# Parameter-token attention, layer norm, then a ternary-weight convolutional feed-forward block

A Trainium2 kernel in raw Bass for eight cores, and a series of changes to it. Each change is traced through the code, then its result is given.

The kernel first runs passes over 512-token blocks: TensorE multiplies `KT` with `xT_sb` into `pB`, ScalarE applies Gelu, `mm2` multiplies the result with `V_sb`, and `ln1` normalizes each 128-row tile, stores it to `y_sc` and quantizes it for `yqT_sc`. Between these steps `wstep` averages the absolute weights, then writes ternary weights to `w1T_sc` and `w2T_sc`. A second loop over windows runs `m3`, the three taps, Silu, a maximum per token, a requantization and the second matmul, and the last norm writes `out_hbm`. Each compute instruction and DMA printed here is recorded by `O` on one engine's stream, with the semaphore counts it waits for, if any, and at most one to raise. The tokens kept in `last`, `fr`, `ms_free`, `z_free` and similar tables are what order reuse of a buffer.

## The inputs

The reference program's inputs, by name, type and shape, before any split over the cores:

~~~text
L0_attn_inputs: float32 [16, 2048, 1024]
L0_attn_key_param_tokens: float32 [4096, 1024]
L0_attn_value_param_tokens: float32 [4096, 1024]
L0_ffn_w1: float32 [4096, 1024]
L0_ffn_conv_w: float32 [4096, 1, 3]
L0_ffn_conv_b: float32 [4096]
L0_ffn_w2: float32 [1024, 4096]
~~~

## The kernel

This version passes the check below. Parts that the changes do not touch are left out, as marked.

~~~python
import contextlib
import numpy as np
import concourse.bass as bass
import concourse.mybir as mybir
from concourse.ap import AP
from concourse.bass_utils import run_bass_kernel_spmd
F32 = mybir.dt.float32
BF16 = mybir.dt.bfloat16
I32 = mybir.dt.int32
I16 = mybir.dt.int16
I8 = mybir.dt.int8
F8 = mybir.dt.float8e4
AF = mybir.ActivationFunctionType
ALU = mybir.AluOpType
AX = mybir.AxisListType
ENGINES = ("sync", "gpsimd", "vector", "scalar", "tensor")
MAGIC = 12582912.0
def W(*items):
    out = []
    for it in items:
        if it is None:
            continue
        if isinstance(it, tuple) and it and all(
                sub is None or isinstance(sub, tuple) for sub in it):
            for sub in it:
                if sub is not None and sub[1] > 0:
                    out.append(sub)
            continue
        s, v = it
        if v > 0:
            out.append((s, v))
    return tuple(out)
TRUNCATE_AT = None
class Sched:
    def __init__(self):
        self.streams = {e: [] for e in ENGINES}
        self.cnt = {}
        self.seq = 0
        self.sections = {}
    def mark(self, name):
        self.sections[name] = (self.seq, dict(self.cnt))
    def n(self, sem):
        return self.cnt.get(sem, 0)
    def cur(self, sem):
        return (sem, self.cnt.get(sem, 0))
    def op(self, eng, emit, waits=(), inc=None, inc_n=1):
        if inc is not None:
            self.cnt[inc] = self.cnt.get(inc, 0) + inc_n
        co = {}
        for s, v in waits:
            if co.get(s, -1) < v:
                co[s] = v
        self.streams[eng].append(
            (tuple(co.items()), emit, (inc, inc_n) if inc else None, self.seq))
        self.seq += 1
        return (inc, self.cnt[inc]) if inc else None
    def barrier(self):
        f = W(*[(s, v) for s, v in self.cnt.items()])
        for e in ENGINES:
            self.streams[e].append((f, None, None, self.seq))
        self.seq += 1
# ... lines 62 to 85 left out
def build_core(D=1024, S=4096, H=4096, L=2048, Bc=2):
    TA = 512
    T = Bc * L
# ... lines 89 to 97 left out
    UW = 512
    NWT = 4
# ... lines 100 to 105 left out
    x_in = nc.dram_tensor("x", [T, D], F32, kind="ExternalInput").ap()
    xT_in = nc.dram_tensor("xT", [nA, 128, d8 * TA], F32, kind="ExternalInput").ap()
    kT_in = nc.dram_tensor("kT", [nKc, 128, d8 * kc_w], F32, kind="ExternalInput").ap()
    v_in = nc.dram_tensor("v", [128, s32 * D], F32, kind="ExternalInput").ap()
    w1T_in = nc.dram_tensor("w1T", [D, H], F32, kind="ExternalInput").ap()
    w2T_in = nc.dram_tensor("w2T", [H, D], F32, kind="ExternalInput").ap()
    cwb_in = nc.dram_tensor("cwb", [H, 4], F32, kind="ExternalInput").ap()
    out_hbm = nc.dram_tensor("out", [T, D], F32, kind="ExternalOutput").ap()
    y_sc = nc.dram_tensor("y_sc", [T, D], F32, kind="Internal").ap()
    yqT_sc = nc.dram_tensor("yqT_sc", [D, T], BF16, kind="Internal").ap()
    w1T_sc = nc.dram_tensor("w1T_sc", [D, H], F8, kind="Internal").ap()
    w2T_sc = nc.dram_tensor("w2T_sc", [H, D], F8, kind="Internal").ap()
    outer = contextlib.ExitStack()
    sbuf = lambda name, shape, dt=F32: outer.enter_context(nc.sbuf_tensor(name, shape, dt))
# ... lines 120 to 125 left out
    sems = {s: outer.enter_context(nc.semaphore(s)) for s in sem_names}
    sc = Sched()
    O = sc.op
    pA = outer.enter_context(nc.psum_tensor("pA", [128, 2048], F32))
    pB = outer.enter_context(nc.psum_tensor("pB", [128, 1536], F32))
    pC = pB[:, 1024:1536]
    pDf = outer.enter_context(nc.psum_tensor("pD", [128, 512], F32))
# ... lines 133 to 147 left out
    def ident_init(g, buf):
        return g.affine_select(out=buf[:], in_=buf[:], compare_op=ALU.not_equal,
                               fill=1.0, base=0, pattern=[[-1, 128]],
                               channel_multiplier=1)
    KT = R1.bitcast(BF16)
# ... lines 153 to 161 left out
    X = sbuf("X", [128, 4224], F32)
    Z = sbuf("Z", [128, 5120], F32)
# ... lines 164 to 207 left out
    def load_xT(i):
        return O("gpsimd", lambda g, i=i: g.dma_start(
            out=xT_sb[:], in_=xT_in[i]),
            W(last["xT"]), "qxT", 16)
# ... lines 212 to 219 left out
    xT_ok = load_xT(0)
    k_ok, v_ok = [], []
    for c in range(nKc):
        k_ok.append(O("gpsimd", lambda g, c=c: g.dma_start(
            out=KT[:, d8 * kc_w * c:d8 * kc_w * (c + 1)], in_=kT_in[c]),
            (), f"qk{c}", 16))
    O("gpsimd", lambda g: g.memset(identb[:], 0.0), (), "gp")
    O("gpsimd", lambda g: ident_init(g, identb), W(sc.cur("gp")), "gp")
    O("gpsimd", lambda g: g.memset(identf[:], 0.0), (), "gp")
    O("gpsimd", lambda g: ident_init(g, identf), W(sc.cur("gp")), "gp")
    for buf, val in ((ones_c, 1.0), (ones_sq, 1.0), (mhalf, -0.5)):
        O("gpsimd", lambda g, b=buf, v=val: g.memset(b[:], v), (), "gp")
    consts_ok = sc.cur("gp")
    for c in range(nVc):
        v_ok.append(O("gpsimd", lambda g, c=c: g.dma_start(
            out=V_sb[:, D * vc_n * c:D * vc_n * (c + 1)],
            in_=v_in[:, D * vc_n * c:D * vc_n * (c + 1)]),
            (), f"qv{c}", 16))
    x_ld = {}
    def load_x(n):
        b = n % 3
        x_ld[n] = O("gpsimd", lambda s, n=n, b=b: s.dma_start(
            out=z[b][:], in_=x_in[128 * n:128 * (n + 1), :]),
            W(z_free[b]), f"qx{b}", 16)
    units = ([(w1T_in, w1T_sc, r, cc, 0) for r in range(d8) for cc in range(H // UW)]
             + [(w2T_in, w2T_sc, r, cc, 1) for r in range(h32) for cc in range(D // UW)])
    nU = len(units)
    wst = {"ld": 0, "n": 0, "free": [None] * NWT, "qfree": [None] * 2, "scale_ok": None}
    w_ld = {}
    def issue_wload():
        u = wst["ld"]
        if u >= 2 * nU:
            return
        wst["ld"] += 1
        src, _, r, cc, _ = units[u % nU]
        b = u % NWT
        w_ld[u] = O("sync", lambda s, src=src, r=r, cc=cc, b=b: s.dma_start(
            out=wtmp[b][:], in_=src[128 * r:128 * (r + 1), UW * cc:UW * (cc + 1)]),
            W(wst["free"][b]), f"qg{b}", 16)
    sums_ok = [None, None]
    def mean_unit(u, on_act):
        b = u % NWT
        if on_act:
            O("scalar", lambda s: s.activation(
                wtmp[b][:], wtmp[b][:], AF.Abs, accum_out=wsum[:, u:u + 1]),
                W(w_ld.pop(u)), "ac")
            wst["free"][b] = sums_ok[0] = sc.cur("ac")
        else:
            O("vector", lambda v: v.reduce_sum(
                wsum[:, u:u + 1], wtmp[b][:], axis=AX.X, apply_absolute_value=True),
                W(w_ld.pop(u)), "ve")
            wst["free"][b] = sums_ok[1] = sc.cur("ve")
        issue_wload()
    def sums_total():
        O("vector", lambda v: v.reduce_sum(wtot[:, 0:1], wsum[:, 0:nU1], axis=AX.X),
          W(*sums_ok), "ve")
        O("vector", lambda v: v.reduce_sum(wtot[:, 1:2], wsum[:, nU1:nU1 + nU2], axis=AX.X),
          W(*sums_ok), "ve")
        wst["tot_ok"] = sc.cur("ve")
    def mean_finalize():
        O("tensor", lambda t: t.matmul(pC[:, 8:10], ones_sq[:], wtot[:],
                                       start=True, stop=True),
          W(wst["tot_ok"], consts_ok, last["pC"]), "pe")
        O("vector", lambda v: v.tensor_scalar(wtot[:], pC[:, 8:10], 1.0 / (H * D), 1e-5,
                                              ALU.mult, ALU.max), W(sc.cur("pe")), "ve")
        last["pC"] = sc.cur("ve")
        O("vector", lambda v: v.reciprocal(wsc[:], wtot[:]), W(sc.cur("ve")), "ve")
        wst["scale_ok"] = sc.cur("ve")
        O("vector", lambda v: v.reciprocal(mwv[:], wsc[:]), W(sc.cur("ve")), "ve")
        O("vector", lambda v: v.tensor_scalar(m2s_col[:], mwv[:, 1:2], 1.0 / 127.0, None,
                                              ALU.mult), W(sc.cur("ve")), "ve")
        wst["mw_ok"] = sc.cur("ve")
        wst["wq_col_ok"] = sc.cur("ve")
    def tern_unit(u):
        b, qb = u % NWT, u % 2
        _, dst, r, cc, col = units[u - nU]
        O("vector", lambda v, b=b, col=col: v.tensor_scalar(
            wqi[:], wtmp[b][:], wsc[:, col:col + 1], None, ALU.mult),
            W(w_ld.pop(u), wst["scale_ok"], sc.cur("ve")), "ve")
        O("vector", lambda v, qb=qb: v.tensor_scalar(
            wqb[qb][:], wqi[:], 1.0, -1.0, ALU.min, ALU.max, saturate=False),
            W(sc.cur("ve"), wst["qfree"][qb]), "ve")
        wst["free"][b] = sc.cur("ve")
        wst["qfree"][qb] = O("sync", lambda s, dst=dst, r=r, cc=cc, qb=qb: s.dma_start(
            out=dst[128 * r:128 * (r + 1), UW * cc:UW * (cc + 1)], in_=wqb[qb][:]),
            W(sc.cur("ve")), f"qs{qb}", 16)
        issue_wload()
    means = list(range(nU))
    terns = list(range(nU, 2 * nU))
    pause = []
    def wstep(n, on_act=False):
        for _ in range(n):
            if means:
                mean_unit(means.pop(0), on_act)
                if not means:
                    sums_total()
                    pause[:] = [None] * 3
            elif pause:
                pause.pop()
                if not pause:
                    mean_finalize()
            elif terns:
                tern_unit(terns.pop(0))
    def emit_yq(n, q_ok):
        b = n % 2
        for j in range(d8):
            O("tensor", lambda t, j=j, b=b: t.transpose(
                pD[:, 128 * j:128 * (j + 1)],
                yqb[b][:, 128 * j:128 * (j + 1)], identb[:]),
                W(q_ok, last["pD"], consts_ok) if j == 0 else (),
                "pe" if j == d8 - 1 else None)
        yqb_free[b] = sc.cur("pe")
        O("vector", lambda v, b=b: v.tensor_copy(yqT_sb[:], pD[:]),
          W(sc.cur("pe"), yqTs_free[0]), "ve")
        last["pD"] = sc.cur("ve")
        yqTs_free[0] = O("gpsimd", lambda s, n=n, b=b: s.dma_start(
            out=yqT_sc.rearrange("(j p) t -> p j t", p=128)[:, :, 128 * n:128 * (n + 1)],
            in_=yqT_sb[:].rearrange("p (j t) -> p j t", j=d8)),
            W(sc.cur("ve")), "qq0", 16)
        yqT_st[n] = yqTs_free[0]
    for n in range(3):
        load_x(n)
    wst["free"] = [v_ok[-1]] * NWT
    for _ in range(NWT):
        issue_wload()
    def kcol(ss, j):
        return d8 * kc_w * (128 * ss // kc_w) + kc_w * j + (128 * ss) % kc_w
    pend_yq = []
    put_off = []
    later = []
    def ln1(n, tt, zb, ps, banks, mm_ok, rl2_ok):
        t = {}
        def evac():
            O("vector", lambda v: v.scalar_tensor_tensor(
                z[zb][:], ps, rl2[:, tt:tt + 1], z[zb][:],
                ALU.mult, ALU.add), W(mm_ok, rl2_ok, x_ld.pop(n)), "ve")
            t["z"] = sc.cur("ve")
            for free, k in banks:
                free[k] = t["z"]
        def stats():
            for bb in range(nbn):
                O("vector", lambda v, bb=bb: v.bn_stats(
                    bnst[:, 6 * bb:6 * (bb + 1)], z[zb][:, 512 * bb:512 * (bb + 1)]),
                    W(t["z"]), "ve")
        def aggr():
            O("vector", lambda v: v.bn_aggr(mv[:], bnst[:]), W(sc.cur("ve")), "ve")
            O("vector", lambda v: v.tensor_scalar(ve1[:], mv[:, 1:2], 1e-5, None, ALU.add),
              W(sc.cur("ve")), "ve")
            t["mv"] = sc.cur("ve")
            t["rstd"] = O("gpsimd", lambda g: g.tensor_tensor(
                rstd[:], ve1[:], mhalf[:, 0:1], ALU.pow),
                W(sc.cur("ve"), consts_ok), "gp")
        def norm():
            O("vector", lambda v: v.tensor_scalar(
                z[zb][:], z[zb][:], mv[:, 0:1], rstd[:], ALU.subtract, ALU.mult),
                W(t["rstd"], t["z"], t["mv"]), "ve")
            t["y"] = sc.cur("ve")
            t["st"] = O("gpsimd", lambda s: s.dma_start(
                out=y_sc[128 * n:128 * (n + 1), :], in_=z[zb][:]),
                W(t["y"]), f"qy{zb}", 16)
            y_st[n] = t["st"]
        def maxabs():
            O("vector", lambda v: v.reduce_max(
                am[:, 0:1], z[zb][:], axis=AX.X, apply_absolute_value=True), W(t["y"]), "ve")
        def scales():
            O("vector", lambda v: v.tensor_scalar(am[:, 0:1], am[:, 0:1], 1e-5, None, ALU.max),
              W(sc.cur("ve")), "ve")
            am_ok = sc.cur("ve")
            O("vector", lambda v: v.reciprocal(am[:, 1:2], am[:, 0:1]), W(am_ok), "ve")
            O("vector", lambda v: v.tensor_scalar(
                ry_all[:, n:n + 1], am[:, 0:1], 1.0 / 127.0, None, ALU.mult),
                W(am_ok), "ve")
            O("vector", lambda v: v.tensor_scalar(am[:, 1:2], am[:, 1:2], 127.0, None, ALU.mult),
              W(sc.cur("ve")), "ve")
            t["am"] = sc.cur("ve")
        def quant1(hh):
            sl = slice(512 * hh, 512 * (hh + 1))
            O("vector", lambda v: v.tensor_scalar(
                qtmp[:], z[zb][:, sl], am[:, 1:2], MAGIC, ALU.mult, ALU.add),
                W(sc.cur("ve"), t["am"]), "ve")
            O("vector", lambda v: v.tensor_scalar(
                yqb[n % 2][:, sl], qtmp[:], MAGIC, None, ALU.subtract),
                W(sc.cur("ve"), yqb_free[n % 2]), "ve")
        def done():
            quant1(1)
            z_free[zb] = (t["st"], sc.cur("ve"))
            if n + 3 < nA * nT:
                load_x(n + 3)
            pend_yq.append((n, sc.cur("ve")))
        return [evac, stats, aggr, norm, maxabs, scales, lambda: quant1(0), done]
# ... lines 410 to 425 left out
    def mm2(dst, tt, h, k, free, sig=False):
        O("tensor", lambda t: t.matmul(
            dst, g_sb[:, k * TA + 128 * tt:k * TA + 128 * (tt + 1)],
            V_sb[:, k * D + dw * h:k * D + dw * (h + 1)],
            start=(k == 0), stop=(k == s32 - 1)),
            W(g_ok[k], v_ok[k // vc_n], free if k == 0 else None),
            "pe" if k == s32 - 1 or (sig and k % 2 == 1) else None)
# ... lines 433 to 447 left out
    D1_tok, add_tok = {}, {}
    got = {}
    def load_window(w):
        yq_ok[w] = O("sync", lambda s, w=w: s.dma_start(
            out=yqTw[:].rearrange("p (j t) -> p j t", j=d8),
            in_=yqT_sc.rearrange("(j p) t -> p j t", p=128)[:, :, TA * w:TA * (w + 1)]),
            W(fr["yqTw"], yqT_st[nT * w + nT - 1]), "qt", 16)
    def load_y(n):
        yl[n] = O("sync", lambda s, n=n: s.dma_start(
            out=yw[n % 2][:], in_=y_sc[128 * n:128 * (n + 1), :]),
            W(yw_free[n % 2], y_st[n]), f"ql{n % 2}", 16)
    def load_border(b):
        O("sync", lambda s: s.dma_start(
            out=yqh[:].rearrange("p (j e) -> p j e", j=d8)[:, :, 2 * b - 2:2 * b],
            in_=yqT_sc.rearrange("(j p) t -> p j t", p=128)[:, :, TA * b - 1:TA * b + 1]),
            W(yqT_st[nT * b]), "qh", 16)
    def load_cwb():
        return O("sync", lambda s: s.dma_start(
            out=cwb_sb[:].rearrange("p (c k) -> p c k", c=h32),
            in_=cwb_in.rearrange("(c p) k -> p c k", p=128)), W(v_ok[-1]), "qc", 16)
    cwb_ok = load_cwb()
    def load_ffn():
        fr["yqTw"] = last["xT"]
        load_window(0)
        w1v = W1T[:, 0:d8 * H].rearrange("p (j h) -> p j h", j=d8)
        w1s = w1T_sc.rearrange("(j p) h -> p j h", p=128)
        w_free = W(last["xT"], wst["qfree"][0], wst["qfree"][1])
        got["w1"] = [O("sync", lambda s, q=q: s.dma_start(
            out=w1v[:, :, H // 2 * q:H // 2 * (q + 1)],
            in_=w1s[:, :, H // 2 * q:H // 2 * (q + 1)]), w_free, ("qw1", "qw1b")[q], 16)
            for q in range(2)]
        for b in range(1, nW - 1):
            load_border(b)
    def diag_of(src, ready, buf):
        O("vector", lambda v: v.tensor_tensor(
            buf[:].rearrange("p (c t) -> p c t", c=nT),
            identf[:].unsqueeze(1).to_broadcast([128, nT, 128]),
            src.unsqueeze(2).to_broadcast([128, nT, 128]), ALU.mult),
            W(ready, fr["diag"], consts_ok, yqb_free[0]), "ve")
        return sc.cur("ve")
    def rows_to_all(dst_psum, free_tok, ready, buf):
        fr["diag"] = O("tensor", lambda t: t.matmul(dst_psum, ones_sq[:], buf[:],
                                                    start=True, stop=True),
                       W(ready, free_tok), "pe")
        return fr["diag"]
    def s_prep_a(w, buf):
        return diag_of(ryw[:, nT * w:nT * (w + 1)], got["ryw"], buf)
    def s_buf(w):
        return max(w - 1, 0) % 2
    def copy_s(w, ok):
        S_ok[w] = O("scalar", lambda s: s.activation(S_sb[s_buf(w)][:], pDf[:], AF.Copy),
                    W(ok, fr[f"S{s_buf(w)}"], yqTs_free[0] if w == 2 else None), "ac")
        last["pD"] = S_ok[w]
    def s_prep_b(w, ready, buf):
        copy_s(w, rows_to_all(pDf[:], last["pD"], ready, buf))
    def ffn_setup():
        old = W(last["acc"], wst["qfree"][0], wst["qfree"][1])
        O("vector", lambda v: v.memset(corr[:], 0.0), old, "ve")
        for i in range(3):
            O("vector", lambda v, i=i: v.memset(htr[i][:, 0:TA + 2:TA + 1], 0.0), old, "ve")
        got["zero"] = sc.cur("ve")
        scale_rows(0, nT)
        return s_prep_a(0, ca[2])
    def scale_rows(n0, n1):
        O("vector", lambda v: v.tensor_scalar(
            ryw[:, n0:n1], ry_all[:, n0:n1], mwv[:, 0:1], None, ALU.mult),
            W(wst["mw_ok"], sc.cur("ve")), "ve")
        got["ryw"] = sc.cur("ve")
# ... lines 516 to 533 left out
    def border_scales():
        O("tensor", lambda t: t.matmul(pDf[:, 0:nH], ones_sq[:], shd[:],
                                       start=True, stop=True),
          W(got["shd"], last["pD"]), "pe")
        O("vector", lambda v: v.tensor_copy(Sh[:], pDf[:, 0:nH]), W(sc.cur("pe")), "ve")
        last["pD"] = got["sh"] = sc.cur("ve")
    def border_mm(o):
        for c in range(8 * o, 8 * o + 8):
            for j in range(d8):
                O("tensor", lambda t, c=c, j=j: t.matmul(
                    pB[:, 1024 + nH * c:1024 + nH * (c + 1)],
                    W1T[:, j * H + 128 * c:j * H + 128 * (c + 1)],
                    yqh[:, j * nH:(j + 1) * nH], start=(j == 0), stop=(j == d8 - 1)),
                    W(got["yqh"], got["w1"][c // 16], ms_free[2]) if j == 0 else (),
                    "pe" if j == d8 - 1 else None)
        got[("hp", o)] = sc.cur("pe")
    def border_corr(o):
        hp = pB[:, 1024 + 8 * nH * o:1024 + 8 * nH * (o + 1)].rearrange(
            "p (c n) -> p c n", c=8)
        bv = bord[:].rearrange("p (c n) -> p c n", c=8)
        O("vector", lambda v: v.tensor_tensor(
            bv, hp, Sh[:].unsqueeze(1).to_broadcast([128, 8, nH]), ALU.mult),
            W(got[("hp", o)], got["sh"], sc.cur("ve")), "ve")
        ok = ms_free[2] = sc.cur("ve")
        cv = corr.rearrange("p (w c e q) -> p e c q w", w=nW, e=2, q=2)
        tv = cwb_sb[:].rearrange("p (c q k) -> p k c q", q=2, k=4)
        sv = bord[:].rearrange("p (c q w e) -> p e c q w", q=2, e=2, w=nW - 1)
        for e, tap, w0 in ((0, 0, 1), (1, 2, 0)):
            for q in range(2):
                O("vector", lambda v, e=e, tap=tap, w0=w0, q=q: v.tensor_tensor(
                    cv[:, e, 4 * o:4 * o + 4, q, w0:w0 + nW - 1], sv[:, e, :, q, :],
                    tv[:, tap, 4 * o:4 * o + 4, q].unsqueeze(2).to_broadcast(
                        [128, 4, nW - 1]), ALU.mult),
                    W(ok, got["zero"], cwb_ok), "ve")
        for c in range(8 * o, 8 * o + 8):
            hl_ok[c] = sc.cur("ve")
    hl_ok = [None] * h32
    win = [0]
    corr_w = corr[:].rearrange("p (w c e q) -> p w c e q", w=nW, e=2, q=2)
    mm3_ok = {}
    def m3_mm(w, c):
        bk = c % (3 if w else 2)
        lo = 512 * bk
        for j in range(d8):
            O("tensor", lambda t, c=c, j=j, lo=lo: t.matmul(
                pB[:, lo:lo + TA],
                W1T[:, j * H + 128 * c:j * H + 128 * (c + 1)],
                yqTw[:, j * TA:(j + 1) * TA], start=(j == 0), stop=(j == d8 - 1)),
                W(yq_ok[w], got["w1"][c // 16], ms_free[bk]) if j == 0 else (),
                "pe" if j == d8 - 1 else None)
        mm3_ok[(w, c)] = sc.cur("pe")
    def m3(w, c):
        if (w, c) not in mm3_ok:
            m3_mm(w, c)
        ok = mm3_ok[(w, c)]
        bk = c % (3 if w else 2)
        lo = 512 * bk
        if c == h32 - 1:
            fr["yqTw"] = ok
        hb = c % 3
        O("vector", lambda v, lo=lo, hb=hb: v.tensor_tensor(
            htr[hb][:, 1:TA + 1], pB[:, lo:lo + TA], S_sb[s_buf(w)][:], ALU.mult),
            W(ok, S_ok[w], htr_free[hb], got["zero"]), "ve")
        ms_free[bk] = sc.cur("ve")
        D1_tok[c] = sc.cur("ve")
        if c == h32 - 1:
            fr[f"S{s_buf(w)}"] = sc.cur("ve")
    def tap_mid(c):
        return c % 2 == 1 and (32, 16, 6)[min(win[0], 2)] <= c < h32 - 2
    def all_vector(c):
        return c >= h32 - 2
    def taps(c):
        hb, cb2 = c % 3, c % 3
# ... lines 607 to 646 left out
    def silu(w, c0, nc_):
        edge = hc[:].rearrange("p (c t e) -> p c t e", e=2, t=TA)[
            :, c0 // 2:(c0 + nc_) // 2, 0:TA:TA - 1, :]
        eng, sem = ("vector", "ve") if all_vector(c0) else ("gpsimd", "gp")
        e_ok = O(eng, lambda g: g.tensor_tensor(
            edge, corr_w[:, w, c0 // 2:(c0 + nc_) // 2, :, :], edge, ALU.add),
            W(add_tok[c0 + nc_ - 1], hl_ok[c0 + nc_ - 1]), sem)
        silu_tok[c0 + nc_] = O("scalar", lambda s: s.activation(
            hc[:, TA * c0:TA * (c0 + nc_)], hc[:, TA * c0:TA * (c0 + nc_)], AF.Silu),
            W(e_ok), "ac")
    def part_max(c0, nc_, t0, t1, dst):
        O("vector", lambda v: v.tensor_reduce(
            dst[:, t0:t1], hct[:, t0:t1, c0 // 2:(c0 + nc_) // 2, :], axis=AX.XY, op=ALU.max,
            apply_absolute_value=True),
            W(silu_tok[c0 + nc_], yqb_free[0], z_free[2], fr["red"], fr["diag"], sc.cur("ve")), "ve")
    def join_max(w):
        rm, p2 = (runmax, pm) if w else (rm0, pm0)
        O("vector", lambda v: v.tensor_tensor(rm[:], p2[:], rm[:], ALU.max),
          W(sc.cur("ve")), "ve")
    def finals_b(w, red_ok):
        rm, dg = (runmax, diag) if w else (rm0, pm0)
        for c in range(nT):
            O("tensor", lambda t, c=c: t.transpose(
                pDf[:, 128 * c:128 * (c + 1)], rm[:, 128 * c:128 * (c + 1)], identf[:]),
                W(red_ok, last["pD"], consts_ok) if c == 0 else (), "pe" if c == nT - 1 else None)
        fr["red"] = sc.cur("pe")
        O("vector", lambda v: v.reduce_max(
            am4[:], pDf[:].rearrange("p (c t) -> p c t", c=nT), axis=AX.X),
            W(sc.cur("pe")), "ve")
        last["pD"] = sc.cur("ve")
        O("vector", lambda v: v.tensor_scalar(am4[:], am4[:], 1e-5, None, ALU.max),
          W(sc.cur("ve")), "ve")
        am_ok = sc.cur("ve")
        O("vector", lambda v: v.reciprocal(s24[:], am4[:]), W(am_ok), "ve")
        O("vector", lambda v: v.tensor_scalar(s24[:], s24[:], 127.0, None, ALU.mult),
          W(sc.cur("ve")), "ve")
        s24_ok = sc.cur("ve")
        d_ok = diag_of(s24[:], s24_ok, dg)
        O("vector", lambda v, w=w: v.tensor_scalar(
            rh2[w % 2][:], am4[:], m2s_col[:], None, ALU.mult), W(am_ok), "ve")
        rh2_ok[w] = sc.cur("ve")
        return d_ok
    def finals_c(w, ready):
        s2_ok[w] = rows_to_all(pDf[:], last["pD"], ready, diag if w else pm0)
    NG = 8
    def quant(w, half, g):
        k = (half * (h32 // NG) + g) % 2
        hw = TA // 2
        o = hw * half
        src = hcp[:, NG // 2 * g:NG // 2 * (g + 1), :, o:o + hw]
        dst = hq[:].rearrange("p (c t) -> p c t", c=h32)[:, NG * g:NG * (g + 1), o:o + hw]
        O("vector", lambda v, k=k, src=src, o=o: v.tensor_tensor(
            qi[k][:].rearrange("p (c e t) -> p c e t", c=NG // 2, e=2), src,
            pDf[:, o:o + hw].unsqueeze(1).unsqueeze(1).to_broadcast([128, NG // 2, 2, hw]),
            ALU.mult),
            W(s2_ok[w], qi_free[k]), "ve")
        d5 = sc.cur("ve")
        if half == 1:
            for c in range(NG * g, NG * (g + 1)):
                hc_free[c] = d5
            last["pD"] = d5
        qi_free[k] = O("scalar", lambda s, k=k, dst=dst: s.activation(
            dst, qi[k][:].rearrange("p (c t) -> p c t", c=NG), AF.Copy),
            W(d5, fr[f"hq{half}"]), "ac")
        hq_ok[(w, half, g)] = qi_free[k]
# ... lines 712 to 728 left out
    def ln2(w, tt, mm_ok):
# ... lines 730 to 732 left out
        def evac():
            O("vector", lambda v: v.scalar_tensor_tensor(
                yw[yb][:], pA[:, 1024 * pr:1024 * pr + D], rh2[w % 2][:, tt:tt + 1], yw[yb][:],
                ALU.mult, ALU.add), W(mm_ok, rh2_ok[w], yl.pop(n)), "ve")
            pA_free[2 * pr] = sc.cur("ve")
        def stats():
            ev = sc.cur("ve")
            for bb in range(2):
                O("vector", lambda v, bb=bb: v.bn_stats(
                    bst[:, 6 * bb:6 * (bb + 1)], yw[yb][:, 512 * bb:512 * (bb + 1)]),
                    W(ev), "ve")
        def aggr():
            O("vector", lambda v: v.bn_aggr(mvb[:], bst[:]), W(sc.cur("ve")), "ve")
            t["mv"] = sc.cur("ve")
            O("vector", lambda v: v.tensor_scalar(veb[:], mvb[:, 1:2], 1e-5, None, ALU.add),
              W(t["mv"]), "ve")
            t["rs"] = O("gpsimd", lambda g: g.tensor_tensor(
                rsb[:], veb[:], mhalf[:, 0:1], ALU.pow), W(sc.cur("ve"), fr["rsb"]), "gp")
        def norm():
            O("vector", lambda v: v.tensor_scalar(
                nmr[:], mvb[:, 0:1], rsb[:], -1.0, ALU.mult, ALU.mult),
                W(t["rs"], t["mv"], fr["nmr"]), "ve")
            o_ok = O("scalar", lambda s: s.activation(
                yw[yb][:], yw[yb][:], AF.Identity, scale=rsb[:], bias=nmr[:]),
                W(sc.cur("ve"), t["rs"]), "ac")
            fr["rsb"] = fr["nmr"] = o_ok
            yw_free[yb] = O("sync", lambda s: s.dma_start(
                out=out_hbm[128 * n:128 * (n + 1), :], in_=yw[yb][:]), W(o_ok), f"qo{yb}", 16)
            if n + 2 < nW * nT:
                load_y(n + 2)
        return [evac, stats, aggr, norm]
    def last_tile(w):
        tt, n = nT - 1, nT * nW - 1
        pr, yb = tt % 2, n % 2
        y_ok = yl.pop(n)
        for h in range(ndh):
            sl = slice(dw * h, dw * (h + 1))
            for k in range(h32):
                O("tensor", lambda t, k=k, h=h: t.matmul(
                    pA[:, 1024 * pr + 512 * h:1024 * pr + 512 * (h + 1)],
                    hq[:, TA * k + 128 * tt:TA * k + 128 * (tt + 1)],
                    W2T[:, D * k + dw * h:D * k + dw * (h + 1)],
                    start=(k == 0), stop=(k == h32 - 1)),
                    W(hq_ok[(w, 1, k // NG)], got["w2"], pA_free[2 * pr]) if k % NG == 0
                    else (), "pe" if k == h32 - 1 else None)
            O("vector", lambda v, h=h, sl=sl: v.scalar_tensor_tensor(
                yw[yb][:, sl], pA[:, 1024 * pr + 512 * h:1024 * pr + 512 * (h + 1)],
                rh2[w % 2][:, tt:tt + 1], yw[yb][:, sl], ALU.mult, ALU.add),
                W(sc.cur("pe"), rh2_ok[w], y_ok), "ve")
            O("vector", lambda v, h=h, sl=sl: v.bn_stats(
                bst[:, 6 * h:6 * (h + 1)], yw[yb][:, sl]), W(sc.cur("ve")), "ve")
        O("vector", lambda v: v.bn_aggr(mvb[:], bst[:]), W(sc.cur("ve")), "ve")
        mv_ok = sc.cur("ve")
        O("vector", lambda v: v.tensor_scalar(veb[:], mvb[:, 1:2], 1e-5, None, ALU.add),
          W(mv_ok), "ve")
        rs_ok = O("gpsimd", lambda g: g.tensor_tensor(
            rsb[:], veb[:], mhalf[:, 0:1], ALU.pow), W(sc.cur("ve"), fr["rsb"]), "gp")
        O("vector", lambda v: v.tensor_scalar(
            nmr[:], mvb[:, 0:1], rsb[:], -1.0, ALU.mult, ALU.mult),
            W(rs_ok, mv_ok, fr["nmr"]), "ve")
        nm_ok = sc.cur("ve")
        O("scalar", lambda s: s.activation(
            yw[yb][:, 0:dw], yw[yb][:, 0:dw], AF.Identity, scale=rsb[:], bias=nmr[:]),
            W(nm_ok, rs_ok), "ac")
        O("vector", lambda v: v.tensor_scalar(
            yw[yb][:, dw:D], yw[yb][:, dw:D], rsb[:], nmr[:], ALU.mult, ALU.add),
            W(nm_ok, rs_ok), "ve")
        for h, ok in ((1, sc.cur("ve")), (0, sc.cur("ac"))):
            O("sync", lambda s, h=h: s.dma_start(
                out=out_hbm[128 * n:128 * (n + 1), dw * h:dw * (h + 1)],
                in_=yw[yb][:, dw * h:dw * (h + 1)]), W(ok), f"qo{yb}", 16)
    def step_due(n=1):
        for _ in range(n):
            if due:
                due.pop(0)()
    def take(mm, n):
        for _ in range(n):
            if mm:
                mm4(*mm.pop(0))
    for i in range(nA):
        g_ok = []
        for ss in range(s32):
            b = ss % 2
            lo = 512 * b
            for j in range(d8):
                O("tensor", lambda t, ss=ss, j=j, lo=lo: t.matmul(
                    pB[:, lo:lo + TA],
                    KT[:, kcol(ss, j):kcol(ss, j) + 128],
                    xT_sb[:, j * TA:(j + 1) * TA],
# ... lines 822 to 825 left out
            O("scalar", lambda s, ss=ss, lo=lo: s.activation(
                g_sb[:, ss * TA:(ss + 1) * TA], pB[:, lo:lo + TA], AF.Gelu),
                W(mm_ok, last["mm2"] if ss == 0 and i > 0 else None), "ac")
            pB_free[b] = sc.cur("ac")
            g_ok.append(sc.cur("ac"))
            O("scalar", lambda s, ss=ss, b=b: s.activation(
                sq[b][:], g_sb[:, ss * TA:(ss + 1) * TA], AF.Square),
                W(sc.cur("ac"), sq_free[b]), "ac")
            if ss == 0:
                O("vector", lambda v, b=b: v.tensor_copy(acc[:], sq[b][:]),
                  W(sc.cur("ac"), last["acc"]), "ve")
            else:
                O("vector", lambda v, b=b: v.tensor_tensor(acc[:], acc[:], sq[b][:], ALU.add),
                  W(sc.cur("ac"), acc_ok), "ve")
            acc_ok = sc.cur("ve")
            sq_free[b] = acc_ok
            if later:
                later.pop(0)()
            elif i > 0 and (means or ss % 4 != 2 or i == nA - 1):
                wstep(1)
            if ss % 8 == 5 and pend_yq:
                emit_yq(*pend_yq.pop(0))
        while later:
            later.pop(0)()
        last["xT"] = sc.cur("pe")
        if i + 1 < nA:
            xT_ok = load_xT(i + 1)
        if i == 0:
            places = [(pA[:, 0:512], pA[:, 512:1024]), (pA[:, 1024:1536], pA[:, 1536:2048]),
                      (pB[:, 0:512], pB[:, 512:1024])]
            pB_old = (pB_free[0], pB_free[1])
            m_ok = {}
            for k in range(s32):
                for tt in range(3):
                    for h in range(ndh):
                        mm2(places[tt][h], tt, h, k, pB_old if tt == 2 else None)
                    m_ok[tt] = sc.cur("pe")
# ... lines 863 to 876 left out
        for tt in range(3 if i == 0 else 0, nT if i + 1 < nA else 2):
# ... lines 878 to 880 left out
            for h in range(ndh):
# ... lines 882 to 884 left out
                if h == 0 and len(pend_yq) == 2:
                    emit_yq(*pend_yq.pop(0))
                if tt == 0 and h == 0:
                    rl2_ok = row_norms()
                    if i == nA - 1:
                        s0_ready = ffn_setup()
            if i == nA - 1 and tt == 0:
                s_prep_b(0, s0_ready, ca[2])
            if i == nA - 1 and tt == 1:
                while pend_yq:
                    emit_yq(*pend_yq.pop(0))
            steps = ln1(n, tt, zb, pA[:, 512 * b0:512 * b0 + D],
                        ((pA_free, b0), (pA_free, b0 + 1)), mm_ok, rl2_ok)
            if tt == nT - 1 and i + 1 < nA:
                wstep(8 if means else 4, True)
                later += steps
                continue
            if i == nA - 1 and tt == 1:
                steps[0]()
                put_off.extend(steps[1:])
                continue
            for q, step in enumerate(steps):
                step()
                if i > 0 and q in (2, 7):
                    wstep(3 if means else 1 + (q == 2), True)
        last["mm2"] = sc.cur("pe")
    tiles = {}
    def change_hands():
        scale_rows(T // 128 - nT + 1, T // 128)
        yw_free[0], yw_free[1] = z_free[0], z_free[1]
        fr["ct"] = yqb_free[1]
        for n in range(2):
            load_y(n)
    def values(k):
        for tt in (2, 3):
            for h in range(ndh):
                b0 = 2 * (tt % 2)
                mm2(pA[:, 512 * (b0 + h):512 * (b0 + h) + dw], tt, h, k, pA_free[b0 + h],
                    tt == 3 and h == 1)
            tiles[tt] = sc.cur("pe")
        if k == s32 - 1:
            hc_free[k - 1] = hc_free[k] = fr["hq0"] = fr["hq1"] = sc.cur("pe")
            two = []
            for tt in (2, 3):
                b0 = 2 * (tt % 2)
                n = (nA - 1) * nT + tt
                two += ln1(n, tt, n % 3, pA[:, 512 * b0:512 * b0 + D],
                           ((pA_free, b0), (pA_free, b0 + 1)), tiles[tt], rl2_ok)
            yq = lambda: emit_yq(*pend_yq.pop(0))
            due.extend(two[0:1] + two[8:9] + two[1:8] + two[9:12] + [yq] + two[12:]
                       + [lambda: None, yq, change_hands])
        elif k % 2 == 1:
            hc_free[k - 1] = hc_free[k] = sc.cur("pe")
    ms_free[0], ms_free[1], ms_free[2] = pB_free[0], pB_free[1], last["pC"]
    borders_setup()
    def handover(c):
        if c in (3, 6, 9, 12):
            border_mm((c - 3) // 3)
            if c == 3:
                border_scales()
        if c in (4, 7, 10, 13):
            border_corr((c - 4) // 3)
        if put_off:
            put_off.pop(0)()
        if c == 10:
            emit_yq(*pend_yq.pop(0))
        if c == 20:
            got["ryw"] = (got["ryw"], sc.cur("ve"))
            got["d1"] = s_prep_a(1, pm0)
        if c == 20:
            got["s1"] = rows_to_all(pDf[:], last["pD"], got["d1"], pm0)
            last["pD"] = got["s1"]
    for w in range(-1, nW):
        mm = [(w, tt, k) for tt in range(nT) for k in range(h32)] if w >= 0 else []
        halves = [0, 1, 2, 3] if w >= 0 else []
        if w + 1 == nW:
            take(mm, 8)
            for g in halves:
                quant(w, 1, g)
                take(mm, 8)
                step_due()
            while len(mm) > h32:
                take(mm, 8)
                step_due()
            step_due(len(due))
            last_tile(w)
            break
        w1 = w + 1
        win[0] = w1
        first = w1 == 0
        prev = []
        if halves:
            quant(w, 1, halves.pop(0))
        for c in range(h32):
            take(mm, 7 if c < 4 else 2 if c < 6 else 1)
            m3(w1, c)
            if first:
                for k in range(0 if c == 0 else c + 2, min(c + 3, s32)):
                    values(k)
            if len(prev) == 2:
                add_taps(*prev.pop(0))
            prev.append((c,) + taps(c))
            if c >= 6 and c % 4 == 2:
                silu(w1, c - 6, 4)
            if first:
                handover(c)
            o, q = ((c - 13) // 8, (c - 13) % 8 // 2) if c < 28 else (2, c - 28)
            if c >= 28 or c >= 13 and c % 2 == 1:
                part_max(8 * o, 8, 128 * q, 128 * q + 128,
                         (pm if o else runmax) if w1 else (pm0 if o else rm0))
            if c == 27:
                join_max(w1)
            if c % 2 == 1 and halves:
                quant(w, 1, halves.pop(0))
            if w1 == 1 and c < 4:
                step_due()
            if c == 9 and not first and w1 + 1 < nW:
                s_ready = s_prep_a(w1 + 1, diag)
            if c == (16 if w1 == 1 else 12) and not first and w1 + 1 < nW:
                s_prep_b(w1 + 1, s_ready, diag)
            if not first and c < 28:
                step_due()
        silu(w1, 28, 2)
        add_taps(*prev.pop(0))
        add_taps(*prev.pop(0))
        silu(w1, 30, 2)
        if w1 + 1 < nW:
            load_window(w1 + 1)
        take(mm, 7)
        if first:
            for c in range(3):
                m3_mm(1, c)
            copy_s(1, got["s1"])
        else:
            step_due()
        join_max(w1)
        for c in (24, 28):
            part_max(c, 4, 0, TA, pm if w1 else pm0)
            join_max(w1)
        max_ok = sc.cur("ve")
        step_due(0 if first else 2)
        take(mm, 40)
        d_ok = finals_b(w1, max_ok)
        if first:
            step_due(2)
        take(mm, 9)
        finals_c(w1, d_ok)
        step_due(0 if first else 2)
        take(mm, 10)
        quant(w1, 0, 0)
        step_due(0 if first else 1)
        quant(w1, 0, 1)
        step_due(0 if first else 1)
        take(mm, len(mm))
        quant(w1, 0, 2)
        step_due(0 if first else 1)
        quant(w1, 0, 3)
    sc.streams["sync"].append((W(sc.cur("qo0"), sc.cur("qo1")), None, None, sc.seq))
    sc.seq += 1
    with nc.Block() as block:
# ... lines 1045 to 1047 left out
_NC_CACHE = {}
def get_program(key=(1024, 4096, 4096, 2048, 2)):
    if key not in _NC_CACHE:
        _NC_CACHE[key] = build_core(*key)
    return _NC_CACHE[key]
def kernel(L0_attn_inputs, L0_attn_key_param_tokens, L0_attn_value_param_tokens,
# ... lines 1054 to 1059 left out
    S, D = k.shape
# ... lines 1061 to 1068 left out
    B, L, D = x.shape
# ... lines 1070 to 1086 left out
~~~

## The check

Each version is built for the chip and then run in the instruction-level simulator with its race detector on. The run must end, and the outputs must be finite and agree with the reference within bounds. A version can fail by a data race (a PSUM bank conflict among them), a semaphore race, a deadlock, NaN or inf, wrong values, a read of memory that it has not written, or a refusal by the build. The simulator fills memory that was never written with NaN and refuses most reads of bytes that still belong to an earlier tile.

## Change 1, to the kernel above

~~~diff
--- before.py
+++ after.py
@@ -967,7 +967,6 @@
                 take(mm, 8)
                 step_due()
             step_due(len(due))
-            last_tile(w)
             break
         w1 = w + 1
         win[0] = w1
~~~

The change deletes the call last_tile(w) that closes the final window, leaving the while loop, step_due(len(due)) and break as they were. Two things are to be checked: whether every 128-row block of out_hbm, that of n = nT * nW - 1 included, still gets its output DMA, and whether the closing sync wait on qo0 and qo1 names counts that the remaining DMAs reach.

In the last iteration `mm` holds 4 tiles of 32 chunks, 128 entries ordered by tt. A first `take(mm, 8)` and the loop over `halves` take 8 + 4 × 8 = 40 of them. `while len(mm) > h32:` then takes 8 at a time from 88 and stops at 32, because 32 > 32 is false. The 32 entries left are exactly those with tt = 3. `step_due(len(due))` runs only closures already queued, and `break` ends the loop over w.

`last_tile(w)` was the code for that tile: with `tt, n = nT - 1, nT * nW - 1` it issued the matmuls into `pA`, the evacuation, the norm and two half-row DMAs to `out_hbm[128 * n:128 * (n + 1), ...]`. With n = 31, rows 3968 to 4095 now receive no output DMA.

The closing wait reads `sc.cur("qo0")` and `sc.cur("qo1")` after all recording. The two removed DMAs raised `qo1` by 32, and the named count drops by the same 32. The run therefore ends normally, with 128 rows of every core's output never written and disagreeing with the reference.

Verdict: it gives wrong values.

Result: the version gave wrong values.

~~~text
output 0 (16, 2048, 1024): relative error 1.768e-01 (under 2e-2 is asked for); farthest at (9, 1947, 304): 0.0 for -5.1314568519592285
~~~

## Change 2, to the kernel above

~~~diff
--- before.py
+++ after.py
@@ -1012,8 +1012,6 @@
             load_window(w1 + 1)
         take(mm, 7)
         if first:
-            for c in range(3):
-                m3_mm(1, c)
             copy_s(1, got["s1"])
         else:
             step_due()
@@ -1022,11 +1020,9 @@
             part_max(c, 4, 0, TA, pm if w1 else pm0)
             join_max(w1)
         max_ok = sc.cur("ve")
-        step_due(0 if first else 2)
+        step_due(2)
         take(mm, 40)
         d_ok = finals_b(w1, max_ok)
-        if first:
-            step_due(2)
         take(mm, 9)
         finals_c(w1, d_ok)
         step_due(0 if first else 2)
~~~

The change drops the early m3_mm calls for window 1's first three chunks and, in the first pass, moves step_due(2) from after finals_b to before it. Two things are to be checked: whether m3 itself issues those chunks into pB under the yq_ok and ms_free waits they need, and whether the two due steps now run ahead of finals_b leave rm0, pDf and max_ok valid for it.

`m3` opens with `if (w, c) not in mm3_ok:` and then calls `m3_mm(w, c)`, so chunks 0 to 2 of window 1 are issued there. Their banks are c % 3. `ms_free[0]` and `ms_free[1]` come from window 0's products at c = 30 and 31, and `ms_free[2]` from `border_corr(3)` at c == 13. `yq_ok[1]` is set by `load_window(w1 + 1)` before window 1 starts. `got["w1"]` was already waited on in window 0, so every token that `m3_mm` waits on exists at the new place.

`values(31)` runs at c == 29 and puts `two[0:1] + two[8:9]` at the head of `due`: the `evac` steps of tiles 30 and 31. They read `pA` and write `z[0]` and `z[1]`. Those two buffers already hold x rows from `load_x(30)` and `load_x(31)` while `part_max` fills `rm0`, and `evac` still needs the rows, so `rm0` lies elsewhere.

`max_ok` is a fixed count taken after the last `join_max`; the evacuations only raise `ve` past it. `pDf` stays under `last["pD"]`, set by `copy_s`. Both places hold.

Verdict: it passes the check.

Result: the version passed the check.

## Change 3, on top of change 2

~~~diff
--- before.py
+++ after.py
@@ -235,6 +235,10 @@
             out=V_sb[:, D * vc_n * c:D * vc_n * (c + 1)],
             in_=v_in[:, D * vc_n * c:D * vc_n * (c + 1)]),
             (), f"qv{c}", 16))
+    O("sync", lambda s: s.dma_start(
+        out=cwb_sb[:].rearrange("p (c k) -> p c k", c=h32),
+        in_=cwb_in.rearrange("(c p) k -> p c k", p=128)), (), "qc", 16)
+    cwb_ok = sc.cur("qc")
     x_ld = {}
     def load_x(n):
         b = n % 3
@@ -345,7 +349,6 @@
     def kcol(ss, j):
         return d8 * kc_w * (128 * ss // kc_w) + kc_w * j + (128 * ss) % kc_w
     pend_yq = []
-    put_off = []
     later = []
     def ln1(n, tt, zb, ps, banks, mm_ok, rl2_ok):
         t = {}
@@ -461,11 +464,6 @@
             out=yqh[:].rearrange("p (j e) -> p j e", j=d8)[:, :, 2 * b - 2:2 * b],
             in_=yqT_sc.rearrange("(j p) t -> p j t", p=128)[:, :, TA * b - 1:TA * b + 1]),
             W(yqT_st[nT * b]), "qh", 16)
-    def load_cwb():
-        return O("sync", lambda s: s.dma_start(
-            out=cwb_sb[:].rearrange("p (c k) -> p c k", c=h32),
-            in_=cwb_in.rearrange("(c p) k -> p c k", p=128)), W(v_ok[-1]), "qc", 16)
-    cwb_ok = load_cwb()
     def load_ffn():
         fr["yqTw"] = last["xT"]
         load_window(0)
@@ -570,8 +568,7 @@
     hl_ok = [None] * h32
     win = [0]
     corr_w = corr[:].rearrange("p (w c e q) -> p w c e q", w=nW, e=2, q=2)
-    mm3_ok = {}
-    def m3_mm(w, c):
+    def m3(w, c):
         bk = c % (3 if w else 2)
         lo = 512 * bk
         for j in range(d8):
@@ -581,13 +578,7 @@
                 yqTw[:, j * TA:(j + 1) * TA], start=(j == 0), stop=(j == d8 - 1)),
                 W(yq_ok[w], got["w1"][c // 16], ms_free[bk]) if j == 0 else (),
                 "pe" if j == d8 - 1 else None)
-        mm3_ok[(w, c)] = sc.cur("pe")
-    def m3(w, c):
-        if (w, c) not in mm3_ok:
-            m3_mm(w, c)
-        ok = mm3_ok[(w, c)]
-        bk = c % (3 if w else 2)
-        lo = 512 * bk
+        ok = sc.cur("pe")
         if c == h32 - 1:
             fr["yqTw"] = ok
         hb = c % 3
@@ -761,46 +752,6 @@
             if n + 2 < nW * nT:
                 load_y(n + 2)
         return [evac, stats, aggr, norm]
-    def last_tile(w):
-        tt, n = nT - 1, nT * nW - 1
-        pr, yb = tt % 2, n % 2
-        y_ok = yl.pop(n)
-        for h in range(ndh):
-            sl = slice(dw * h, dw * (h + 1))
-            for k in range(h32):
-                O("tensor", lambda t, k=k, h=h: t.matmul(
-                    pA[:, 1024 * pr + 512 * h:1024 * pr + 512 * (h + 1)],
-                    hq[:, TA * k + 128 * tt:TA * k + 128 * (tt + 1)],
-                    W2T[:, D * k + dw * h:D * k + dw * (h + 1)],
-                    start=(k == 0), stop=(k == h32 - 1)),
-                    W(hq_ok[(w, 1, k // NG)], got["w2"], pA_free[2 * pr]) if k % NG == 0
-                    else (), "pe" if k == h32 - 1 else None)
-            O("vector", lambda v, h=h, sl=sl: v.scalar_tensor_tensor(
-                yw[yb][:, sl], pA[:, 1024 * pr + 512 * h:1024 * pr + 512 * (h + 1)],
-                rh2[w % 2][:, tt:tt + 1], yw[yb][:, sl], ALU.mult, ALU.add),
-                W(sc.cur("pe"), rh2_ok[w], y_ok), "ve")
-            O("vector", lambda v, h=h, sl=sl: v.bn_stats(
-                bst[:, 6 * h:6 * (h + 1)], yw[yb][:, sl]), W(sc.cur("ve")), "ve")
-        O("vector", lambda v: v.bn_aggr(mvb[:], bst[:]), W(sc.cur("ve")), "ve")
-        mv_ok = sc.cur("ve")
-        O("vector", lambda v: v.tensor_scalar(veb[:], mvb[:, 1:2], 1e-5, None, ALU.add),
-          W(mv_ok), "ve")
-        rs_ok = O("gpsimd", lambda g: g.tensor_tensor(
-            rsb[:], veb[:], mhalf[:, 0:1], ALU.pow), W(sc.cur("ve"), fr["rsb"]), "gp")
-        O("vector", lambda v: v.tensor_scalar(
-            nmr[:], mvb[:, 0:1], rsb[:], -1.0, ALU.mult, ALU.mult),
-            W(rs_ok, mv_ok, fr["nmr"]), "ve")
-        nm_ok = sc.cur("ve")
-        O("scalar", lambda s: s.activation(
-            yw[yb][:, 0:dw], yw[yb][:, 0:dw], AF.Identity, scale=rsb[:], bias=nmr[:]),
-            W(nm_ok, rs_ok), "ac")
-        O("vector", lambda v: v.tensor_scalar(
-            yw[yb][:, dw:D], yw[yb][:, dw:D], rsb[:], nmr[:], ALU.mult, ALU.add),
-            W(nm_ok, rs_ok), "ve")
-        for h, ok in ((1, sc.cur("ve")), (0, sc.cur("ac"))):
-            O("sync", lambda s, h=h: s.dma_start(
-                out=out_hbm[128 * n:128 * (n + 1), dw * h:dw * (h + 1)],
-                in_=yw[yb][:, dw * h:dw * (h + 1)]), W(ok), f"qo{yb}", 16)
     def step_due(n=1):
         for _ in range(n):
             if due:
@@ -899,10 +850,6 @@
                 wstep(8 if means else 4, True)
                 later += steps
                 continue
-            if i == nA - 1 and tt == 1:
-                steps[0]()
-                put_off.extend(steps[1:])
-                continue
             for q, step in enumerate(steps):
                 step()
                 if i > 0 and q in (2, 7):
@@ -944,14 +891,12 @@
                 border_scales()
         if c in (4, 7, 10, 13):
             border_corr((c - 4) // 3)
-        if put_off:
-            put_off.pop(0)()
-        if c == 10:
+        if c == 4:
             emit_yq(*pend_yq.pop(0))
-        if c == 20:
+        if c == 25:
             got["ryw"] = (got["ryw"], sc.cur("ve"))
             got["d1"] = s_prep_a(1, pm0)
-        if c == 20:
+        if c == 26:
             got["s1"] = rows_to_all(pDf[:], last["pD"], got["d1"], pm0)
             last["pD"] = got["s1"]
     for w in range(-1, nW):
@@ -963,11 +908,10 @@
                 quant(w, 1, g)
                 take(mm, 8)
                 step_due()
-            while len(mm) > h32:
+            while mm:
                 take(mm, 8)
                 step_due()
             step_due(len(due))
-            last_tile(w)
             break
         w1 = w + 1
         win[0] = w1
@@ -976,7 +920,10 @@
         if halves:
             quant(w, 1, halves.pop(0))
         for c in range(h32):
-            take(mm, 7 if c < 4 else 2 if c < 6 else 1)
+            if c < 4:
+                take(mm, 8)
+            elif c >= 6:
+                take(mm, 1)
             m3(w1, c)
             if first:
                 for k in range(0 if c == 0 else c + 2, min(c + 3, s32)):
@@ -988,11 +935,11 @@
                 silu(w1, c - 6, 4)
             if first:
                 handover(c)
-            o, q = ((c - 13) // 8, (c - 13) % 8 // 2) if c < 28 else (2, c - 28)
-            if c >= 28 or c >= 13 and c % 2 == 1:
+            o, q = divmod(c - 12, 8)
+            if c >= 12 and q < 4:
                 part_max(8 * o, 8, 128 * q, 128 * q + 128,
                          (pm if o else runmax) if w1 else (pm0 if o else rm0))
-            if c == 27:
+            if c == 24:
                 join_max(w1)
             if c % 2 == 1 and halves:
                 quant(w, 1, halves.pop(0))
~~~

The change loads cwb_sb earlier without the v_ok wait, inlines m3_mm, removes last_tile and put_off, and reschedules handover, take, part_max and join_max. Two things are to be checked: whether no other access to cwb_sb's bytes needs ordering before its DMA, and whether pm0's uses by part_max, join_max, s_prep_a and rows_to_all stay ordered at the new values of c.

In the version it starts from, `load_cwb` already ran before the first pass, waiting only on `v_ok[-1]`. That wait can order it only after start-up work recorded earlier on gpsimd: the loads of `xT_sb`, `KT` and `V_sb` and the constants. All of these are still read after `cwb_sb` is filled, `V_sb` as late as `values(31)`, while `border_corr` reads `cwb_sb` from c == 4 of window 0. They therefore occupy other bytes, and the early DMA disturbs none. It raises `qc` to 16, the count in `cwb_ok` that `border_corr` waits for.

In window 0 `part_max` fills `pm0` at c = 20 to 23 and `join_max` reads it at c == 24. At c == 25 `got["ryw"]` takes `sc.cur("ve")`, which covers that read, before `diag_of` overwrites `pm0`. At c == 26 `rows_to_all` waits on `got["d1"]` and sets `fr["diag"]`. The next `part_max` writes of `pm0`, c = 28 to 31, wait on it. The tokens that the two groups of writes wait on, `silu_tok[16]` and `silu_tok[24]`, exist from c = 18 and 26.

With `put_off` gone, tile 29's `done` runs in the last pass, so `pend_yq` holds its entry at c == 4, and `emit_yq` writes `pD` after `last["pD"]`, left by `border_scales` at c == 3.

`while mm:` empties what is left of the 128 entries, tt = 3 included.

Verdict: it passes the check.

Result: the version passed the check.

## Change 4, to the kernel above

~~~diff
--- before.py
+++ after.py
@@ -235,6 +235,10 @@
             out=V_sb[:, D * vc_n * c:D * vc_n * (c + 1)],
             in_=v_in[:, D * vc_n * c:D * vc_n * (c + 1)]),
             (), f"qv{c}", 16))
+    O("sync", lambda s: s.dma_start(
+        out=cwb_sb[:].rearrange("p (c k) -> p c k", c=h32),
+        in_=cwb_in.rearrange("(c p) k -> p c k", p=128)), (), "qc", 16)
+    cwb_ok = sc.cur("qc")
     x_ld = {}
     def load_x(n):
         b = n % 3
~~~

The change adds an early sync DMA of cwb_in into cwb_sb, incrementing qc with no waits, while the later load_cwb call stays. Two things are to be checked: whether the two DMA writes of cwb_sb are ordered against each other by a semaphore wait, and whether the qc count in the cwb_ok that border_corr waits on implies that both have landed.

The added `O("sync", ...)` writes `cwb_sb` with the empty wait `()` and raises `qc` to 16. `cwb_ok = load_cwb()` is still there and records a second DMA on the same stream over the same `out` view. Its only wait is `W(v_ok[-1])`, a count raised by the last `V_sb` load on gpsimd. It asks nothing of `qc`.

Sync issues the two in order, but the Trainium skill's page "DMA: Bandwidth & Descriptors" says that within one queue of one engine an earlier transfer is only sure to have finished reading, not writing; a wait on its completion semaphore is what orders them. No such wait stands between these two writes of the same 128 × 128 floats, so they race.

The reader is covered. The second call returns `("qc", 32)`, two DMAs of 16 give 32, and `border_corr` waits on that full sum, so both have landed. Both carry the same bytes of `cwb_in`, so a chip would read the same values; the detector's demand that the writes be ordered is what is broken.

Verdict: it fails with a data race.

Result: the version failed with a data race.

~~~text
RaceCondition: Single-core race (core 0)
WRITE(cwb_sb) without proper synchronization with prior op WRITE(cwb_sb) that updates qc to 16, but this WRITE only waited on qc >= 0. Both are SDMA packets (numbered per (queue, engine) ring, over the whole run, in the order their producers registered them): prior is packets on HWDGE queue of SP (qSPDynamicHW) engines 0,1,2,3,4,5,6,7,8,9,10,11,12,13,14,15 (#0 on engine 0); current is packets on HWDGE queue of SP (qSPDynamicHW) engines 0,1,2,3,4,5,6,7,8,9,10,11,12,13,14,15 (#5 on engine 0): same ring (engine 0), but no packet from #0 up to (not including) #5 carries DMB or WB, and a bit on the [cut]
[cut]
~~~

## Change 5, on top of change 3

~~~diff
--- before.py
+++ after.py
@@ -274,16 +274,14 @@
                 W(w_ld.pop(u)), "ve")
             wst["free"][b] = sums_ok[1] = sc.cur("ve")
         issue_wload()
-    def sums_total():
+    def mean_finalize():
         O("vector", lambda v: v.reduce_sum(wtot[:, 0:1], wsum[:, 0:nU1], axis=AX.X),
           W(*sums_ok), "ve")
         O("vector", lambda v: v.reduce_sum(wtot[:, 1:2], wsum[:, nU1:nU1 + nU2], axis=AX.X),
           W(*sums_ok), "ve")
-        wst["tot_ok"] = sc.cur("ve")
-    def mean_finalize():
         O("tensor", lambda t: t.matmul(pC[:, 8:10], ones_sq[:], wtot[:],
                                        start=True, stop=True),
-          W(wst["tot_ok"], consts_ok, last["pC"]), "pe")
+          W(sc.cur("ve"), consts_ok, last["pC"]), "pe")
         O("vector", lambda v: v.tensor_scalar(wtot[:], pC[:, 8:10], 1.0 / (H * D), 1e-5,
                                               ALU.mult, ALU.max), W(sc.cur("pe")), "ve")
         last["pC"] = sc.cur("ve")
@@ -310,17 +308,11 @@
         issue_wload()
     means = list(range(nU))
     terns = list(range(nU, 2 * nU))
-    pause = []
     def wstep(n, on_act=False):
         for _ in range(n):
             if means:
                 mean_unit(means.pop(0), on_act)
                 if not means:
-                    sums_total()
-                    pause[:] = [None] * 3
-            elif pause:
-                pause.pop()
-                if not pause:
                     mean_finalize()
             elif terns:
                 tern_unit(terns.pop(0))
~~~

The change merges sums_total into mean_finalize and removes pause, so the finalizing work is issued in the same wstep as the last mean_unit. Two things are to be checked: whether the matmul's sc.cur("ve") wait covers both reduce_sum writes of wtot and, through sums_ok, all of wsum, and whether last["pC"] orders its write of pC[:, 8:10] after earlier accesses at the new position.

`mean_unit` records `sums_ok[0]` from `ac` or `sums_ok[1]` from `ve` after each write of a `wsum` column, and in `wstep` the test `if not means:` holds only after the last of the 128 calls. Both `reduce_sum` instructions wait on `W(*sums_ok)`, the newest count of each engine, so every column is written. They raise `ve` twice, and the matmul's `sc.cur("ve")` is taken after the second, so both columns of `wtot` are ready. The overwrite of `wtot` by `tensor_scalar` waits for that matmul's `pe` count.

`pC[:, 8:10]` is columns 1032 and 1033 of `pB`. The pass matmuls write at `lo = 512 * b` with b 0 or 1, and the part of `pB` in `places` also ends at 1024. `last["pC"]` is looked up when `mean_finalize` runs, so the matmul waits for the newest token, and the reading `tensor_scalar` leaves a new one. The call stays inside `wstep`, as in the version it starts from.

`tern_unit` sits in the `elif` branch, so its first call follows `wst["scale_ok"]`.

Verdict: it passes the check.

Result: the version passed the check.

## Change 6, to the kernel above

~~~diff
--- before.py
+++ after.py
@@ -899,10 +899,6 @@
                 wstep(8 if means else 4, True)
                 later += steps
                 continue
-            if i == nA - 1 and tt == 1:
-                steps[0]()
-                put_off.extend(steps[1:])
-                continue
             for q, step in enumerate(steps):
                 step()
                 if i > 0 and q in (2, 7):
~~~

The change deletes the branch that put off the ln1 steps of tile tt == 1 in the last pass, so they run at once with the usual wstep calls. Two things are to be checked: whether pend_yq holds that tile's entry when handover calls emit_yq at c == 10, and whether the earlier writes to z[zb], yqb and the ln1 scratch stay ordered against other users of those bytes.

Tile 29 is i = 7, tt = 1. Just before its `ln1`, `while pend_yq:` empties the list. With the branch gone, `for q, step in enumerate(steps):` runs all eight steps, and the last, `done`, appends tile 29. The steps of tiles 30 and 31 enter `due` only in `values(31)`, at c == 29. At c == 10 the list therefore holds exactly one entry, and `put_off` is simply empty. In the kernel above no printed `wstep` call follows tile 28, yet all ternary weights get written, so the two added `wstep` calls find nothing left to do.

`evac` writes `z[2]` after `x_ld.pop(n)`. `quant1` writes `yqb[1]` after `yqb_free[1]`, set when tile 27 was emitted; tile 27's steps sat in `later`, drained earlier in this pass. For the scratch, `stats` waits on `t["z"]`, a `ve` count past all of tile 28's steps, which covers `bnst`, `mv`, `am` and `qtmp`. gpsimd writes `rstd` after `sc.cur("ve")`, past tile 28's `norm`, and `norm` waits on `t["rstd"]`.

Later users keep their tokens: `z_free[2]` is set before `part_max` first asks for it at c == 13, and the `emit_yq` at c == 10 waits on the recorded `q_ok`.

Verdict: it passes the check.

Result: the version passed the check.
